# A change to a kernel

A Trainium2 kernel in raw Bass. Each change is traced through the code before it is run; then its result is given, and at the end why.

## The inputs

From the reference program:

~~~python
kernel_name = 'mk_gnn_resnorm_d4_gnn_r8_c5eed4'
~~~

The reference program's inputs, by name, type and shape:

~~~text
x: float32 [6250, 256]
src: int32 [100000]
dst: int32 [100000]
edge_attr_3: float32 [100000, 3]
edge_type_16: int32 [100000]
edge_type_20: int32 [100000]
edge_type_32: int32 [100000]
edge_weight1: float32 [100000, 1]
L0_gnn_bases: float32 [8, 256, 256]
L0_gnn_w_comp: float32 [32, 8]
L1_gnn_weight: float32 [16, 256, 256]
L1_gnn_gate_weight: float32 [16, 256, 1]
L2_gnn_W: float32 [256, 256]
L2_gnn_a_src: float32 [8, 32]
L2_gnn_a_dst: float32 [8, 32]
L2_gnn_edge_W: float32 [256, 3]
L2_gnn_edge_b: float32 [256]
L2_gnn_bias: float32 [256]
L3_gnn_weight: float32 [20, 256, 256]
~~~

## The kernel

This version passes the check below. Parts that the changes do not touch are left out, as marked.

~~~python
from contextlib import ExitStack
import concourse.bass as bass
from concourse import mybir
F32 = mybir.dt.float32
F32R = mybir.dt.float32r
I32 = mybir.dt.int32
U8 = mybir.dt.uint8
BF16 = mybir.dt.bfloat16
ALU = mybir.AluOpType
ACT = mybir.ActivationFunctionType
AX = mybir.AxisListType
P = 128
D = 256
HEADS, HD = 8, 32
HROW = HEADS * (HD + 1)
GROW = HEADS + D
W2C = D + 2 * HEADS
BASES = 8
R0, R1, R3 = 32, 16, 20
BIG = 1.0e30
EPS = 1e-5
G = 8
U = 2 * G
RH = 4
RU = RH * G
FIELDS = 9
DST, SRC, T32, T16, T20, NORM, ATTR = range(7)
def build(nc, x, edges, dst_last, bases, w_compT, w1, gate1T, w2, w2T, a_src, a_dst, edge_wT,
          edge_b, bias2, w3, ident_one, out, stop=None):
    N = out.shape[0]
    NWIN = x.shape[0] // P
    NW1 = -(-N // P)
    TILES = edges.shape[0]
    STEPS = TILES + NW1 - 1
    SLOT = -(-STEPS // NW1)
    KP = -(-STEPS // RU) * RU
    KC = -(-KP // P)
    ITERS = KP // U
    RITERS = KP // RU
    QS = P // HEADS
    QM = KP // QS
    NSC = KP * HEADS
    BLK = 4
    assert NWIN % 2 == 0 and KP + G <= KC * P and KP % QS == 0 and QM % BLK == 0 and KP < 256 * 4 and STEPS <= KP <= SLOT * NW1 and NW1 < 64
    table = nc.dram_tensor("table", (NWIN * P, R0 * D), F32).ap()
    w0_dram = nc.dram_tensor("w0_dram", (R0, D, D), F32).ap()
    attr_dram = nc.dram_tensor("attr_dram", (KC * P, 9, P), BF16).ap()
    place_dram = nc.dram_tensor("place_dram", (KP // G + 1, G * P), BF16).ap()
    rows_dram = nc.dram_tensor("rows_dram", (KP // G, P, G * GROW), F32).ap()
    gat_table = nc.dram_tensor("gat_table", (NW1 * P, GROW), F32).ap()
    table1 = nc.dram_tensor("table1", (NW1 * P, R1 * D), F32).ap()
    x1_dram = nc.dram_tensor("x1_dram", (NW1 * P, D), F32).ap()
    x2_dram = nc.dram_tensor("x2_dram", (NW1 * P, D), F32).ap()
    with ExitStack() as ctx:
# ... lines 55 to 62 left out
        X = sb("X", [P, NWIN, D])
        A, A_r = sb_both("A", [P, 2 * NSC + 16])
        W, W_r = sb_both("W", [P, 2 * NSC])
        dloc = sb("dloc", [P, KP + G])
        norm = sb("norm", [P, KP + G])
        srcf = sb("srcf", [P, KP])
        types = sb("types", [P, 3, KP], U8)
        idx = sb("idx", [P, KP + RU], I32)
        win = sb("win", [1, KP], U8)
# ... lines 72 to 84 left out
        S = sb("S", [P, G, HEADS])
# ... lines 86 to 89 left out
        gate = sb("gate", [P, 2, R1])
        col = sb("col", [P, 8])
        ps = ctx.enter_context(nc.psum_tensor("ps", [P, 8, 512], F32))
        acc = A[:, 0:NWIN * GROW].rearrange("p (w c) -> p w c", c=GROW)
        UNIT = 3 * 512
        WF = 2 * R1 * D
# ... lines 96 to 103 left out
        place = work[:, 1024:2048].bitcast(BF16).rearrange("p (h c) -> p h c", h=2)
        def w_rel(rels, low):
            return W_r[:, low * WHALF:low * WHALF + 2 * rels * D].rearrange("p (c n) -> p c n", c=2)
# ... lines 107 to 109 left out
        gate_w = work[:, 1536:1536 + 2 * R1].rearrange("p (c r) -> p c r", c=2)
# ... lines 111 to 116 left out
        NR = U
        SB = 3
        last_acc = A[:, 0:NWIN * D].rearrange("p (w c) -> p w c", c=D)
        last_marks = W[:, 0:G * P].rearrange("p (s e) -> p s e", e=P)
        ROWS = N - (NW1 - 1) * P
        f_ring = ring[:, 0:NR, 0:D]
        f_halves = W_r[:, WF:WF + 6 * 2 * D].rearrange("p (s t c) -> p s t c", t=2, c=D)
        NH = 6
        f_marks = W[:, WF + 6 * 2 * D:WF + 6 * 2 * D + G * P].rearrange("p (s e) -> p s e", e=P)
        f_high = W_r[:, 0:WF].rearrange("p (c n) -> p c n", c=2)
        f_low = A_r[:, 0:WF].rearrange("p (c n) -> p c n", c=2)
        f_unit = [A[:, WF + v * 2048:WF + (v + 1) * 2048] for v in range(2)]
        f_raw = [A[:, WF + 4096:WF + 4096 + 1024].rearrange("p (c n) -> p c n", c=2), targets1[:, :].rearrange("p (c n) -> p c n", c=2)]
        f_xin = onehot[:, 0:4, :].rearrange("p (u c) e -> p u (c e)", u=2)
        f_xs = onehot[:, 4:8, :].rearrange("p (u c) e -> p u (c e)", u=2)
        e_marks = A[:, 0:G * P].rearrange("p (s e) -> p s e", e=P)
        w2nat = A[:, 1024:1536].rearrange("p (c a) -> p c a", c=2)
        xb = A[:, 1536:2048].rearrange("p (u c) -> p u c", u=2)
        gat_stage = A[:, 2048:2048 + 2 * W2C].rearrange("p (u c) -> p u c", u=2)
# ... lines 136 to 141 stand in the diff
        alphaT = W[:, 0:NSC]
        keyT = W[:, NSC:2 * NSC]
        maxT = W[:, NSC:2 * NSC]
        penalty = A[:, 0:NSC + 1]
        prefix = A[:, NSC + 8:2 * NSC + 8]
        ex = W[:, NSC:2 * NSC].rearrange("p (k h) -> p k h", h=HEADS)
        span = KC * P
        dl_i = A[0:NW1, 0:TILES].bitcast(I32)
        dl_f = A[0:NW1, 800:800 + TILES]
        k_i = A[0:NW1, 1600:1600 + span].bitcast(I32)
        k_f = A[0:NW1, 2500:2500 + span]
        below = A[0:NW1, 3400:3400 + span]
# ... lines 154 to 158 left out
        wB = A[:, 12300:12300 + KP]
# ... lines 160 to 179 left out
        Xflat = X[:, :, :].rearrange("p w c -> p (w c)")
# ... lines 181 to 201 left out
        (q_copied, q_turned, q_xt_high, q_xt_ready, q_bank_full, q_bank_free, q_unit_full,
         q_w_high) = (sem("q_" + n) for n in q_names)
        q_unit_free = [sem(f"q_unit_free{s}") for s in range(4)]
        q_w_low = sem("q_w_low")
        class Pass:
            def __init__(self, weights, rels, r0, total, spare, ahead):
                self.weights, self.rels, self.r0, self.total, self.ahead = weights, rels, r0, total, ahead
                self.banks = rels * D // 512
                self.norms = {R3: 2}.get(total) if not spare else None
                self.unit_banks = [range(0, -(-self.banks // 2)), range(-(-self.banks // 2), self.banks)]
                assert len(self.unit_banks[0]) * 512 <= UNIT and 2 * rels * D <= WHALF and self.banks <= 6
                self.raw = (A[:, 4 * UNIT:4 * UNIT + 2 * rels * D].rearrange("p (c n) -> p c n", c=2)
# ... lines 214 to 225 stand in the diff
         f_bank_free) = (sem("f_" + n) for n in ("w_high", "w_low", "ln", "var", "std", "normed", "turned", "xt_high", "xt_ready",
                                                 "gate_full", "gate_ready", "bank_full", "bank_free"))
        def passes(weights, total, cuts):
            made, r0 = [], total
            for n in reversed(range(len(cuts))):
                r0 -= cuts[n]
                made.insert(0, Pass(weights, cuts[n], r0, total, n > 0, made[0] if made else None))
            assert r0 == 0
            return made
        p0 = passes(w0_dram, R0, (12, 10, 10))
        p3 = passes(w3, R3, (10, 10))
        before = dict.fromkeys(q_names + ("unit_free",), 0)
        for p in p0 + p3:
            p.before = dict(before)
            for n, more in (("copied", NWIN), ("turned", NWIN), ("xt_high", NWIN), ("xt_ready", NWIN), ("w_high", p.banks),
                            ("bank_full", NWIN * p.banks), ("bank_free", (NWIN + 1) * p.banks), ("unit_full", 2 * NWIN),
# ... lines 242 to 250 stand in the diff
        gs_ready = sem("gs_ready")
        (a_targets, a_ones, a_encps, a_relu, a_hd, a_prod, a_red, a_alpha) = (
            sem("a_" + n) for n in ("targets", "ones", "encps", "relu", "hd", "prod", "red", "alpha"))
        a_attr = [sem(f"a_attr{h}") for h in range(2)]
        a_spill = [sem(f"a_spill{h}") for h in range(RH)]
        m_copied, m_turned, m_evac, m_exp, m_back, m_out, m_cols, m_row = (sem("m_" + n) for n in (
            "copied", "turned", "evac", "exp", "back", "out", "cols", "row"))
        b_row = [sem(f"b_row{h}") for h in range(RH)]
        b_exp, b_mult, b_onehot, b_done, b_added = (sem("b_" + n) for n in (
            "exp", "mult", "onehot", "done", "added"))
        def relational(ps_list, walk_):
            return [(part, p) for p in ps_list for part in ("split", "pass")] + [("walk", walk_)]
        PHASES = ([("setup", None), ("weights", p0[0])] + relational(p0, walk0)[:-1] + [("fused", walk0), ("gat", walk1)] +
                  [("scores", None), ("softmax", None),
                   ("gather_sum", None), ("norm", 2)] + relational(p3, walk3)[:-1] + [("last", walk3)])
# ... lines 266 to 276 left out
        def _(sp):
# ... lines 278 to 281 left out
            def setup(_):
                load(dl_i, dst_last.partition_broadcast(NW1))
                sp.wait_ge(u_wsel, 1)
                for i4 in range(4):
                    sp.dma_start(wsel[i4 * BASES:(i4 + 1) * BASES, i4 * R0:(i4 + 1) * R0], w_compT).then_inc(u_wrow, 16)
                for half in range(2):
# ... lines 288 to 293 left out
                    for n in range(4):
                        sp.wait_ge(u_wevac, 16 * half + 4 * n + 4)
                        for i4 in range(4):
                            i0 = i4 * IB + half * HB + n * 8
                            sp.dma_start(w0_dram[:, i0:i0 + 8, :].rearrange("r i o -> r (i o)"),
                                         wout[i4 * R0:(i4 + 1) * R0, n % 2, :]).then_inc(u_wst[n % 2], 16)
# ... lines 300 to 302 left out
                for c in range(KC):
                    n = min(P, KP + G - c * P)
# ... lines 305 to 307 left out
                load(X[:, :, :], x.rearrange("(w p) c -> p w c", p=P))
                sp.wait_ge(u_attr, 32 * KC)
                sp.wait_ge(loaded, seen[0])
            def load_raw(ps_):
                for c in range(2):
                    load(ps_.raw[:, c, :].rearrange("p (r o) -> p r o", o=D),
                         ps_.weights[ps_.r0:ps_.r0 + ps_.rels, c * P:(c + 1) * P, :].rearrange("r p o -> p r o"))
# ... lines 315 to 317 left out
            def store_table(ps_):
                if ps_.ahead is not None:
                    load_raw(ps_.ahead)
                rows = ps_.table.rearrange("(w p c) -> w p c", p=P, c=ps_.total * D)
                with sp.Fori(0, NWIN // 2) as i:
                    for u in range(2):
                        for v in range(2):
                            s, banks = 2 * u + v, ps_.unit_banks[v]
                            c0 = ps_.r0 * D + banks[0] * 512
                            sp.wait_ge(q_unit_full, i * 4 + (s + 1 + ps_.before["unit_full"]))
                            sp.dma_start(rows[bass.ds(i * 2 + u, 1), :, c0:c0 + len(banks) * 512].squeeze(0),
                                         stage[:, s, 0:len(banks) * 512]).then_inc(q_unit_free[s], 16)
# ... lines 330 to 354 left out
            def norm_loads(layer):
                if layer == 2:
                    load_raw(p3[0])
                    sp.wait_ge(loaded, seen[0])
            def fused_transfers(_):
                tab = walk1.table.rearrange("(w p c) -> w p c", p=P, c=R1 * D)
# ... lines 361 to 371 left out
                def store_unit(q, v):
                    sp.wait_ge(f_bank_free, 8 * q + 4 * v + 4)
# ... lines 374 to 423 left out
            def spill(_):
                sp.wait_ge(a_ones, 1)
                def attributes(i, h):
# ... lines 427 to 429 left out
                    sp.dma_start(place[:, h % 2, :], place_dram[bass.ds(i * RH + h, 1)].squeeze(0).partition_broadcast(P)).then_inc(a_attr[h % 2], 16)
# ... lines 431 to 440 left out
            def take_up(_):
                load(X[:, 0:NW1, :], x2_dram.rearrange("(w p) c -> w p c", p=P).rearrange("w p c -> p w c"))
# ... lines 443 to 449 left out
            def last_stores(wk):
                full = out[0:(NW1 - 1) * P, :].rearrange("(w p) c -> p w c", p=P)
                for p in range(NW1):
# ... lines 453 to 456 left out
                    sp.dma_start(out[bass.ds(at * P, ROWS), :], X[0:ROWS, bass.ds(at, 1), :].squeeze(1)).then_inc(stored, 16)
                sp.dma_start(full[ROWS:P], X[ROWS:P, 0:NW1 - 1, :]).then_inc(stored, 16)
# ... lines 459 to 462 left out
        def _(pool):
# ... lines 464 to 471 left out
                pool.memset(ident[:, :], 0.0).then_inc(u_ident, 1)
                pool.wait_ge(u_ident, 1)
                pool.affine_select(out=ident[:, :], in_=ident[:, :], compare_op=ALU.not_equal, fill=1.0,
                                   base=0, pattern=[[-1, P]], channel_multiplier=1).then_inc(u_ident, 1)
                pool.wait_ge(u_tile, 1)
                for c in range(KC):
                    pool.indirect_dma_start(out=rec[:, c, :, :].rearrange("p f e -> p (f e)").bitcast(I32), out_offset=None,
                                            in_=edges.rearrange("t f e -> t (f e)"),
                                            in_offset=bass.IndirectOffsetOnAxis(ap=tile_i[:, c:c + 1], axis=0)).then_inc(u_rec, 16)
                pool.wait_ge(u_rec, 16 * KC)
            def fused_gathers(wk):
                src = wk.table.rearrange("(a o) -> a o", o=D)
# ... lines 484 to 490 stand in the diff
                with pool.Fori(0, RITERS) as i:
                    for h, place_ in enumerate(score_rows):
                        pool.wait_ge(gs_ready, i * RH + (h + 1))
                        pool.wait_ge(a_spill[h], i * 16 + 16)
                        pool.sem_inc(claimed, 1)
                        for j in range(G):
                            pool.indirect_dma_start(out=place_[:, j, :], out_offset=None, in_=gat_table,
                                                    in_offset=bass.IndirectOffsetOnAxis(ap=ix[:, h, j:j + 1], axis=0)
                                                    ).then_inc(got_half[h], 16)
            def weigh(_):
                with pool.Fori(0, RITERS) as i:
                    for h, half in enumerate(sum_rows):
                        rows = half[:, :, HEADS:GROW].rearrange("p k (h d) -> p k h d", d=HD)
                        pool.wait_ge(b_exp, i * RH + (h + 1))
                        pool.tensor_tensor(rows, rows, half[:, :, 0:HEADS].unsqueeze(3).to_broadcast([P, G, HEADS, HD]),
# ... lines 506 to 508 left out
        def _(dve):
            done = [0]
            def ch(ins):
                ins.then_inc(dve_done, 1)
                done[0] += 1
                dve.wait_ge(dve_done, done[0])
            def setup(_):
# ... lines 516 to 524 left out
                ch(dve.tensor_scalar(junk, dl_f, w128_f, 0.0, ALU.is_lt, ALU.add, accum_out=below_count))
                ch(dve.scalar_tensor_tensor(first_step, w128_f, 1.0 / P, below_count, ALU.mult, ALU.add))
                ch(dve.tensor_scalar(end2, w128_f, float(P), None, ALU.add))
                ch(dve.tensor_scalar(junk, dl_f, end2, 0.0, ALU.is_lt, ALU.add, accum_out=next_count))
                ch(dve.scalar_tensor_tensor(count, next_count, 1.0, below_count, ALU.add, ALU.subtract))
                ch(dve.tensor_scalar(place2[:, 1:2], w128_f, 1.0 / P, None, ALU.mult))
                ch(dve.scalar_tensor_tensor(key, count, 64.0, place2[:, 1:2], ALU.mult, ALU.add))
# ... lines 532 to 537 left out
                ch(dve.tensor_scalar(before_it, ps[0:NW1, 3, 0:NW1], key, 0.0, ALU.is_lt, ALU.add, accum_out=rank))
                ch(dve.tensor_tensor(counts_before, before_it, ps[0:NW1, 3, 64:64 + NW1], ALU.mult))
                ch(dve.tensor_reduce(first2, counts_before, AX.X, ALU.add))
                ch(dve.tensor_tensor(end2, first2, count, ALU.add))
# ... lines 542 to 548 left out
                for c in range(2):
                    n = min(span // 2, KP - c * (span // 2))
# ... lines 551 to 554 left out
                ch(dve.tensor_tensor(tile_f, ps[:, 2, 0:2 * KC].rearrange("p (c t) -> p c t", t=2)[:, :, 0], step_f, ALU.add))
# ... lines 556 to 561 left out
                for f in range(6):
                    for c in range(KC):
                        m, n = f * KC + c, min(P, KP - c * P)
# ... lines 565 to 578 left out
                ch(dve.scalar_tensor_tensor(dloc[:, 0:KP], wB, -float(P), dloc[:, 0:KP], ALU.mult, ALU.add))
                ch(dve.memset(dloc[:, STEPS:KP + G], -1.0))
                ch(dve.memset(norm[:, KP:KP + G], 0.0))
                ch(dve.memset(idx[:, KP:KP + RU], 0.0))
            def split(ps_):
                for b in range(ps_.banks):
                    bank = slice(b * 512, (b + 1) * 512)
                    low = w_rel(ps_.rels, 1)[:, :, bank]
                    dve.wait_ge(q_w_high, b + (1 + ps_.before["w_high"]))
                    dve.tensor_tensor(low, ps_.raw[:, :, bank], w_rel(ps_.rels, 0)[:, :, bank].bitcast(F32), ALU.subtract).then_inc(q_w_low, 1)
            def copies(ps_):
                def to_place(window, u):
# ... lines 591 to 593 left out
                    else:
                        dve.tensor_copy(xs[:, u, :], X[:, bass.ds(window, 1), :].squeeze(1)).then_inc(q_copied, 1)
# ... lines 596 to 609 left out
            def window_registers(i, h):
                _, regs = nc.values_load_multi_w_load_instructions(
                    win[0:1, bass.ds(i * U + h * G, G)], engines=[dve.engine], min_val=0, max_val=NWIN - 1,
                    skip_runtime_bounds_check_because="a step's window counts windows that have begun, at most all of them")
                return regs
            def steps(width, weighed, onehot_ready, step_done, added, granted):
# ... lines 616 to 620 left out
                with dve.Fori(0, ITERS) as i:
                    for h in range(2):
                        regs = window_registers(i, h)
                        for j in range(G):
                            dve.wait_ge(step_done, i * U + (h * G + j + 1 + granted))
                            build(bass.ds(i * U + (h * G + j + G), 1), j)
                            dve.wait_ge(added, i * U + (h * G + j + G))
                            a = acc[:, bass.ds(regs[j], 1), 0:width].squeeze(1)
                            dve.tensor_tensor(a, a, ps[:, j, 0:width], ALU.add).then_inc(added, 1)
                dve.wait_ge(added, KP + G)
                dve.wait_ge(onehot_ready, KP + G)
            def register_of(table_, k, most):
                _, (reg,) = nc.values_load_multi_w_load_instructions(
                    table_[0:1, k:k + 1], engines=[dve.engine], min_val=0, max_val=most,
                    skip_runtime_bounds_check_because="the place of a window, one of all")
                return reg
            def row_norm(wk, stage_, p, j, acc_):
                g = stage_ * NW1 + p
                h = f_xin[:, g % 2, :]
                if j == 1:
# ... lines 641 to 643 left out
                    dve.wait_ge(wk.added, min(KP, SLOT * (p + 1)))
                    dve.scalar_tensor_tensor(h, acc_[:, bass.ds(at, 1), :].squeeze(1), 0.0, h if stage_ < 2 else X[:, bass.ds(at, 1), :].squeeze(1),
                                             ALU.max, ALU.add).then_inc(f_ln, 1)
                if j == 2:
                    dve.wait_ge(f_ln, 3 * g + 1)
                    dve.bn_stats(row6[:, g % 2, :], h).then_inc(f_ln, 1)
                if j == 3:
                    dve.wait_ge(f_ln, 3 * g + 2)
                    dve.bn_aggr(moments[:, g % 2, 0:2], row6[:, g % 2, :]).then_inc(f_var, 1)
                if j == 6:
                    dve.wait_ge(f_std, g + 1)
                    dve.reciprocal(moments[:, g % 2, 3:4], moments[:, g % 2, 2:3]).then_inc(f_ln, 1)
            def normalise_row(g):
                if g >= 2:
                    dve.wait_ge(f_x_out[g % 2], 16 * (g // 2))
                    dve.wait_ge(f_turned, g - 1)
# ... lines 660 to 666 stand in the diff
                for k in range(G):
                    mark(k)
                window = register_of(win, 0, NWIN - 1)
                for k in range(NW1 + 1):
                    for j in range(SLOT):
                        s = k * SLOT + j
# ... lines 673 to 685 stand in the diff
            def fused(wk):
                ch(dve.scalar_tensor_tensor(idx[:, 0:KP], srcf[:, :], float(wk.rels), types[:, wk.tcol, :], ALU.mult, ALU.add))
                dve.sem_inc(wk.ix_ready, 1)
                ch(dve.memset(X[:, :, :], 0.0))
                for b in range(8):
                    bank = slice(b * 512, (b + 1) * 512)
                    dve.wait_ge(f_w_high, b + 1)
                    dve.tensor_tensor(f_low[:, :, bank], f_raw[b % 2], f_high[:, :, bank].bitcast(F32), ALU.subtract).then_inc(f_w_low, 1)
                def turned(p):
# ... lines 695 to 701 stand in the diff
                    dve.wait_ge(f_xt_high, p + 1)
                    dve.tensor_tensor(xt_low[:, p % 2, :, :], turned(p), xt_high[:, p % 2, :, :].bitcast(F32), ALU.subtract).then_inc(f_xt_ready, 1)
                def rows(k, j):
                    p = k - 1
                    row_norm(wk, 0, p, j, X)
                    if j == 7:
                        normalise_row(p)
                    if j == 13:
# ... lines 710 to 716 stand in the diff
                dve.sem_inc(wk.ix_ready, 1)
                ch(dve.memset(small[:, :], 0.0))
                ch(dve.memset(enc_w[:, :], 0.0))
                dve.sem_inc(z_zero, 1)
                ch(dve.memset(X[:, :, :], 0.0))
                def bias_part(p):
                    g = NW1 + p
                    dve.wait_ge(f_normed, g + 1)
                    dve.wait_ge(f_x_out[g % 2], 16 * (g // 2))
                    dve.tensor_tensor(xb[:, g % 2, :], f_xs[:, g % 2, :], bias_row, ALU.add).then_inc(g_biased, 1)
                def xt_part(p):
                    if p >= 2:
                        dve.wait_ge(g_out, p - 1)
                    dve.wait_ge(f_turned, NW1 + p + 1)
                    dve.tensor_copy(xt[:, p % 2, :, :], ps[:, SB1, 0:D].rearrange("p (c n) -> p c n", c=2)).then_inc(g_xt, 1)
                def rows(k, j):
                    p = k - 1
                    if k == 1 and j == 0:
                        heads()
                    row_norm(wk, 1, p, j, X)
                    if j == 7:
                        normalise_row(NW1 + p)
                    if j == 8:
# ... lines 740 to 746 stand in the diff
                dve.sem_inc(wk.ix_ready, 1)
                ch(dve.memset(A[:, 0:NWIN * D], 0.0))
                def rows(k, j):
                    p = k - 1
                    g = 2 * NW1 + p
                    row_norm(wk, 2, p, j, last_acc)
                    if j == 7:
                        at = register_of(order, p, NW1 - 1)
# ... lines 755 to 761 stand in the diff
                dve.tensor_scalar(row if to is None else to, row, stat[:, 0, bass.ds(window, 1)],
                                  stat[:, 2, bass.ds(window, 1)], ALU.subtract, ALU.mult).then_inc(done_, 1)
            def residual_norm(layer):
                mean, var, rstd = stat[:, 0, :], stat[:, 1, :], stat[:, 2, :]
                if layer == 2:
                    a = acc[:, :, HEADS:GROW]
                    ch(dve.tensor_scalar(acc[:, :, 0:HEADS], acc[:, :, 0:HEADS], 1e-10, None, ALU.max))
                    ch(dve.reciprocal(acc[:, :, 0:HEADS], acc[:, :, 0:HEADS]))
                    ah = a.rearrange("p w (h d) -> p w h d", d=HD)
                    ch(dve.tensor_tensor(ah, ah, acc[:, :, 0:HEADS].unsqueeze(3).to_broadcast([P, NWIN, HEADS, HD]), ALU.mult))
                    ch(dve.tensor_tensor(X[:, :, :], a, X[:, :, :], ALU.add))
                with dve.Fori(0, NWIN // 2) as i:
                    for u in range(2):
                        dve.bn_stats(row_stats[:, bass.ds(i * 2 + u, 1), :].squeeze(1),
                                     X[:, bass.ds(i * 2 + u, 1), :].squeeze(1)).then_inc(ln_stats, 1)
                dve.wait_ge(ln_stats, NWIN * (layer - 1))
                mean_e, dev_e, mean_o, dev_o = (row_stats[:, :, n] for n in (1, 2, 4, 5))
                ch(dve.tensor_tensor(mean, mean_e, mean_o, ALU.add))
# ... lines 780 to 782 left out
                ch(dve.tensor_tensor(var, dev_e, dev_o, ALU.add))
                ch(dve.scalar_tensor_tensor(var, rstd, D / 4.0, var, ALU.mult, ALU.add))
                ch(dve.tensor_scalar(var, var, 1.0 / D, EPS, ALU.mult, ALU.add))
# ... lines 786 to 802 left out
            def scores(_):
                ch(dve.tensor_copy(idx[:, 0:KP], srcf[:, :]))
# ... lines 805 to 814 left out
                def target_matrices(i, h):
                    dve.wait_ge(a_attr[h % 2], i * (64 * RH // 2) + (h // 2 * 64 + 64))
                    dve.tensor_scalar(targets[h % 2], place[:, h % 2, :], col[:, 7:8], None, ALU.is_equal).then_inc(a_targets, 1)
                target_matrices(0, 0)
                with dve.Fori(0, RITERS) as i:
                    for h in range(RH):
                        def reduce_pair(n, q):
# ... lines 822 to 824 left out
                            dve.tensor_reduce(S[:, 2 * q:2 * q + 2, :], prod[:, q % 2].rearrange("p e (h d) -> p e h d", d=HD + 1),
                                              AX.X, ALU.add).then_inc(a_red, 1)
# ... lines 827 to 840 left out
                        dve.tensor_tensor(alpha[:, bass.ds(i * RU + h * G, G), :], S[:, :, :],
                                          score_rows[h][:, :, 0:HEADS], ALU.add).then_inc(a_alpha, 1)
# ... lines 843 to 845 left out
            def softmax(_):
                ch(dve.memset(X[:, NW1:NWIN, :], 0.0))
# ... lines 848 to 850 left out
                dv = dloc[:, 0:KP].rearrange("p (q m) -> p q m", q=QS)
                with dve.Fori(0, QM // BLK) as i:
                    dve.wait_ge(m_turned, i + 1)
                    for b in range(BLK):
# ... lines 855 to 857 left out
                        ins = dve.tensor_copy(key, dv[:, :, bass.ds(i * BLK + b, 1)].to_broadcast([P, QS, HEADS]))
                    ins.then_inc(m_copied, 1)
# ... lines 860 to 862 left out
                ch(dve.tensor_reduce(col[:, 0:1], penalty[:, 1:NSC], AX.X, ALU.min))
# ... lines 864 to 866 left out
                ch(dve.tensor_tensor_scan(prefix, penalty[:, 0:NSC], alphaT, -BIG, ALU.add, ALU.max))
# ... lines 868 to 875 left out
                ch(dve.tensor_scalar(link, link, -1.0, BIG, ALU.add, ALU.mult))
# ... lines 877 to 881 left out
                def carries(lnk, ends, rev, out_row):
                    ch(dve.tensor_tensor(pen_q, lnk, whole, ALU.add))
# ... lines 884 to 887 left out
                    ch(dve.tensor_tensor_scan(c_hq, a_hq, b_hq, -BIG, ALU.add, ALU.max))
# ... lines 889 to 901 left out
                ch(dve.tensor_tensor_scan(prefix, penalty[:, 0:NSC], alphaT, col[:, 6:7], ALU.add, ALU.max))
                ch(dve.tensor_tensor_scan(maxT[:, ::-1], penalty[:, 1:NSC + 1][:, ::-1], prefix[:, ::-1], -BIG, ALU.add, ALU.max))
# ... lines 904 to 911 left out
                ch(dve.tensor_tensor_scan(maxT[:, ::-1], penalty[:, 1:NSC + 1][:, ::-1], prefix[:, ::-1], col[:, 6:7], ALU.add, ALU.max))
# ... lines 913 to 916 left out
                with dve.Fori(0, QM // BLK) as i:
                    dve.wait_ge(m_back, i + 2)
                    for b in range(BLK):
                        ins = dve.tensor_copy(exq[:, :, bass.ds(i * BLK + b, 1), :].squeeze(2),
                                              ps[:, 2, b * P:(b + 1) * P].rearrange("p (q h) -> p q h", h=HEADS))
                    ins.then_inc(m_out, 1)
# ... lines 923 to 929 left out
        def _(act):
# ... lines 931 to 937 left out
            def split(ps_):
                for b in range(ps_.banks):
                    bank = slice(b * 512, (b + 1) * 512)
                    act.activation(w_rel(ps_.rels, 0)[:, :, bank], ps_.raw[:, :, bank], ACT.Copy).then_inc(q_w_high, 1)
            def evacuate(ps_):
                act.sem_inc(q_bank_free, ps_.banks)
                for s in range(4):
                    act.sem_inc(q_unit_free[s], 16)
                with act.Fori(0, NWIN // 2) as i:
                    for u in range(2):
                        for v in range(2):
                            s = 2 * u + v
                            act.wait_ge(q_unit_free[s], i * 16 + (16 + ps_.before["unit_free"]))
                            for k, b in enumerate(ps_.unit_banks[v]):
                                dst = stage[:, s, k * 512:(k + 1) * 512]
                                act.wait_ge(q_bank_full, i * (2 * ps_.banks) + (u * ps_.banks + b + 1 + ps_.before["bank_full"]))
                                act.activation(dst, ps[:, b, :], ACT.Copy).then_inc(q_bank_free, 1)
                            act.wait_ge(q_bank_free, i * (2 * ps_.banks) + ((u + 1) * ps_.banks + ps_.unit_banks[v][-1] + 1 + ps_.before["bank_free"]))
# ... lines 956 to 958 left out
                act.activation(moments[:, g % 2, 2:3], moments[:, g % 2, 1:2], ACT.Sqrt, bias=eps[:, :]).then_inc(f_std, 1)
            def fused_copies(wk):
                for b in range(8):
                    bank = slice(b * 512, (b + 1) * 512)
                    act.wait_ge(f_raw_in[b % 2], 32 * (b // 2 + 1))
                    act.activation(f_high[:, :, bank], f_raw[b % 2], ACT.Copy).then_inc(f_w_high, 1)
                def gates_of(q):
                    act.wait_ge(f_gate_full, q + 1)
                    act.activation(gate[:, q % 2, :], ps[:, SB, D:D + R1], ACT.Sigmoid).then_inc(f_gate_ready, 1)
                def evacuate_bank(q, b):
                    v = b // 4
                    if b % 4 == 0 and q >= 1:
# ... lines 971 to 977 stand in the diff
                                             ACT.Copy, scale=gate[:, q % 2, 2 * b + i:2 * b + i + 1])
                    ins.then_inc(f_bank_free, 1)
                for k in range(NW1 + 2):
                    p, q = k - 1, k - 2
                    for j in range(SLOT):
                        if 0 <= p < NW1 and j == 5:
# ... lines 984 to 991 stand in the diff
                    deviation(2 * NW1 + p)
            def std(layer):
                act.wait_ge(ln_var, layer - 1)
                act.activation(stat[:, 2, :], stat[:, 1, :], ACT.Sqrt).then_inc(ln_std, 1)
            def gat_copies(wk):
                for p in range(NW1):
                    _, (at,) = nc.values_load_multi_w_load_instructions(
                        order[0:1, p:p + 1], engines=[act.engine], min_val=0, max_val=NW1 - 1,
                        skip_runtime_bounds_check_because="the order is a permutation of the windows")
                    deviation(NW1 + p)
                    act.wait_ge(g_out, p + 1)
                    if p >= 2:
                        act.wait_ge(g_stored[p % 2], 16 * (p // 2))
                    bank = ps[:, SB1 + 1 + p % 2, :]
# ... lines 1006 to 1037 left out
        def _(pe):
# ... lines 1039 to 1063 left out
            def products(ps_):
                high, low = w_rel(ps_.rels, 0), w_rel(ps_.rels, 1)
                def turn_window(n, u):
                    pe.wait_ge(q_copied, n + (1 + ps_.before["copied"]))
                    for c in range(2):
                        ins = pe.transpose(ps[:, 6 + u, c * P:(c + 1) * P], xs[:, u, c * P:(c + 1) * P], ident[:, :])
                    ins.then_inc(q_turned, 1)
                def body(i, more):
                    for u in range(2):
                        pe.wait_ge(q_xt_ready, i * 2 + (u + 1 + ps_.before["xt_ready"]))
                        for b in range(ps_.banks):
                            pe.wait_ge(q_bank_free, i * (2 * ps_.banks) + (u * ps_.banks + b + 1 + ps_.before["bank_free"]))
                            terms = [(xt_high, high, c) for c in range(2)] + [(xt_high, low, c) for c in range(2)] + [(xt_low, high, c) for c in range(2)]
                            for n, (rows, w, c) in enumerate(terms):
                                ins = pe.matmul(ps[:, b, :], rows[:, u, c, :], w[:, c, b * 512:(b + 1) * 512],
                                                start=(n == 0), stop=(n == len(terms) - 1))
                            ins.then_inc(q_bank_full, 1)
                        if more:
                            turn_window(i * 2 + (u + 2), u)
                for u in range(2):
                    turn_window(u, u)
# ... lines 1085 to 1096 stand in the diff
                        pe.wait_ge(f_gate_ready, p)
                    pe.wait_ge(f_normed, p + 1)
                    for c in range(2):
                        ins = pe.transpose(ps[:, SB, c * P:(c + 1) * P], f_xs[:, p % 2, c * P:(c + 1) * P], ident[:, :])
                    ins.then_inc(f_turned, 1)
                def gate_products(q):
                    pe.wait_ge(f_xt_ready, q + 1)
                    for n in range(4):
                        ins = pe.matmul(ps[:, SB, D:D + R1], (xt_high, xt_low)[n // 2][:, q % 2, n % 2, :].bitcast(F32), gate_w[:, n % 2, :],
                                        start=(n == 0), stop=(n == 3))
# ... lines 1107 to 1136 stand in the diff
                    for c in range(2):
                        for k in range(2):
                            ins = pe.matmul(ps[:, 7, 16 * c:16 * c + 16], w2nat[:, k, c * P:(c + 1) * P], small[:, 16 * k:16 * k + 16],
                                            start=(k == 0), stop=(k == 1))
                        ins.then_inc(z_ps, 1)
                def turn_row(p):
                    g = NW1 + p
                    if p >= 1:
                        pe.wait_ge(g_xt, p)
                    pe.wait_ge(f_normed, g + 1)
                    for c in range(2):
                        ins = pe.transpose(ps[:, SB1, c * P:(c + 1) * P], f_xs[:, g % 2, c * P:(c + 1) * P], ident[:, :])
                    ins.then_inc(f_turned, 1)
                def out_row(p):
                    if p == 0:
                        pe.wait_ge(g_moved, 1)
                    if p >= 2:
                        pe.wait_ge(g_row, p - 1)
                        pe.wait_ge(g_hbuf, 2 * (p - 1))
                    pe.wait_ge(g_xt, p + 1)
                    for c in range(2):
                        ins = pe.matmul(ps[:, SB1 + 1 + p % 2, 0:W2C], xt[:, p % 2, c, :], w2ext[:, c, :], start=(c == 0), stop=(c == 1))
                    ins.then_inc(g_out, 1)
                for k in range(NW1 + 1):
                    p = k - 1
# ... lines 1162 to 1168 stand in the diff
                            turn_row(p)
                        if p >= 0 and j == 15:
                            out_row(p)
            def scores(_):
                pe.sem_inc(a_hd, G)
                targets = [onehot, targets1[:, :].rearrange("p (k e) -> p k e", e=P)]
                with pe.Fori(0, RITERS) as i:
                    for h in range(RH):
                        _, regs = nc.values_load_multi_w_load_instructions(
                            win[0:1, bass.ds(i * RU + h * G, G)], engines=[pe.engine], min_val=0, max_val=NWIN - 1,
                            skip_runtime_bounds_check_because="a step's window counts windows that have begun, at most all of them")
                        pe.wait_ge(a_attr[h % 2], i * (64 * RH // 2) + (h // 2 * 64 + 64))
                        for q in range(4):
                            n, e = i * (2 * G) + (h * 4 + q), q % 2
                            pe.wait_ge(a_relu, n + 1)
                            for k in range(2):
                                j = 2 * q + k
                                ins = pe.matmul(ps[:, 2 * e + k, 0:HROW], attrT[:, h % 2, j * P:(j + 1) * P], enc_b[:, :], start=True, stop=True)
                            ins.then_inc(a_encps, 1)
# ... lines 1188 to 1190 left out
                            for k in range(2):
                                j = 2 * q + k
                                ins = pe.matmul(ps[:, 4 + 2 * e + k, 0:HROW], targets[h % 2][:, j, :], hbuf[:, bass.ds(regs[j], 1), :].squeeze(1),
                                                start=True, stop=True)
                            ins.then_inc(a_hd, 1)
            def softmax(_):
                with pe.Fori(0, QM // BLK) as i:
                    pe.wait_ge(m_copied, i + 1)
                    pe.wait_ge(m_evac, i * 2 + 2)
                    for b in range(BLK):
                        pe.transpose(ps[:, 0, b * P:(b + 1) * P], work[:, b * P:(b + 1) * P], ident[:, :])
                        ins = pe.transpose(ps[:, 1, b * P:(b + 1) * P], work[:, 512 + b * P:512 + (b + 1) * P], ident[:, :])
                    ins.then_inc(m_turned, 1)
                one = ident[0:1, 0:1]
                for r in range(2):
                    pe.wait_ge(m_cols, 2 * r + 1)
                    for n in ((0, 1, 2, 3) if r == 0 else (3,)):
                        k = n if r == 0 else 0
                        ins = pe.transpose(ps[0:1, 0, k * P:(k + 1) * P], col[:, n:n + 1], ident[:, :])
                    ins.then_inc(m_row, 1)
                    pe.wait_ge(m_cols, 2 * r + 2)
                    for k, n in (((0, 4), (1, 5), (2, 7)) if r == 0 else ((0, 7),)):
                        ins = pe.transpose(ps[:, 1, k:k + 1], rowv(n, 1), one)
                    ins.then_inc(m_row, 1)
                with pe.Fori(0, QM // BLK) as i:
                    pe.wait_ge(m_exp, i + 1)
                    pe.wait_ge(m_out, i + 1)
                    for b in range(BLK):
                        ins = pe.transpose(ps[:, 2, b * P:(b + 1) * P], work[:, b * P:(b + 1) * P], ident[:, :])
                    ins.then_inc(m_back, 1)
# ... lines 1221 to 1262 left out
~~~

## The check

Each version is built for the chip and then run in the instruction-level simulator with its race detector on. The run must end, and the outputs must be finite and agree with the reference within bounds. A version can fail by a data race, a semaphore race, a deadlock, NaN or inf, wrong values, a read of memory that it has not written, or a refusal by the build. The simulator fills memory that was never written with NaN and refuses most reads of bytes that still belong to an earlier tile.

## Change 1, to the kernel above

~~~diff
--- before.py
+++ after.py
@@ -136,6 +136,7 @@
         bias_row = A[:, 2600:2600 + D]
         part, rest = A[0:96, 3000:3000 + HROW // 2].bitcast(BF16), A[0:96, 3200:3200 + HROW]
         SB1 = 4
+        GROUP0, GROUP1 = 3, 4
         assert 2048 + 2 * W2C <= 2600
         assert 8 * 512 == R1 * D and WF + 6 * 2 * D + G * P <= 2 * NSC and WF + 4096 + 1024 <= 2 * NSC + 16
         assert NSC + 1280 + 4 * HROW <= 2 * NSC - U * GROW and U * GROW <= NSC
@@ -214,12 +215,18 @@
                             if spare else W[:, WHALF:WHALF + 2 * rels * D].rearrange("p (c n) -> p c n", c=2))
                 self.table = table.rearrange("n c -> (n c)")[0:NWIN * P * total * D]
         class Walk:
-            def __init__(self, name, rounds, rels, tcol, table_):
+            def __init__(self, name, rounds, rels, tcol, table_, group):
+                self.group = group
                 self.rounds, self.rels, self.tcol, self.table = rounds, rels, tcol, table_
                 self.ix_ready, self.onehot_ready, self.step_done, self.added = (
                     sem(f"{name}_{n}") for n in ("ix_ready", "onehot_ready", "step_done", "added"))
             def arrived(self, i):
                 return 16 * (self.rounds + i + 1)
+            def finished(self, s):
+                return s // self.group + 1
+            def place(self, s):
+                slot = s % (2 * self.group)
+                return ps[:, slot // 2, slot % 2 * D:(slot % 2 + 1) * D]
         f_gate_in = sem("f_gate_in")
         f_x_in, f_x_out, f_raw_in, f_unit_free = ([sem(f"f_{n}{u}") for u in range(2)] for n in ("x_in", "x_out", "raw_in", "unit_free"))
         (f_w_high, f_w_low, f_ln, f_var, f_std, f_normed, f_turned, f_xt_high, f_xt_ready, f_gate_full, f_gate_ready, f_bank_full,
@@ -242,9 +249,9 @@
                             ("unit_free", 16 * (NWIN // 2) + 16)):
                 before[n] += more
         NRR = KP // NR
-        walk0 = Walk("s0", 0, R0, 0, p0[0].table)
-        walk1 = Walk("s1", NRR, R1, 1, table1.rearrange("n c -> (n c)"))
-        walk3 = Walk("s3", 2 * NRR, R3, 2, p3[0].table)
+        walk0 = Walk("s0", 0, R0, 0, p0[0].table, GROUP0)
+        walk1 = Walk("s1", NRR, R1, 1, table1.rearrange("n c -> (n c)"), GROUP1)
+        walk3 = Walk("s3", 2 * NRR, R3, 2, p3[0].table, GROUP1)
         g_loaded, g_xt, g_out, g_row, g_hbuf, g_biased, g_moved = (sem("g_" + n) for n in (
             "loaded", "xt", "out", "row", "hbuf", "biased", "moved"))
         g_stored = [sem(f"g_stored{u}") for u in range(2)]
@@ -484,7 +491,7 @@
                 pool.wait_ge(wk.ix_ready, 1)
                 for s in range(KP):
                     if s >= NR:
-                        pool.wait_ge(wk.step_done, s - NR + 1)
+                        pool.wait_ge(wk.step_done, wk.finished(s - NR))
                     pool.indirect_dma_start(out=f_ring[:, s % NR, :], out_offset=None, in_=src,
                                             in_offset=bass.IndirectOffsetOnAxis(ap=idx[:, s:s + 1], axis=0)).then_inc(got[s % NR], 16)
             def scores(_):
@@ -660,7 +667,7 @@
                 dve.wait_ge(f_ln, 3 * g + 3)
                 dve.tensor_scalar(f_xs[:, g % 2, :], f_xin[:, g % 2, :], moments[:, g % 2, 0:1], moments[:, g % 2, 3:4],
                                   ALU.subtract, ALU.mult).then_inc(f_normed, 1)
-            def fused_steps(wk, acc_, marks_, banks, rows):
+            def fused_steps(wk, acc_, marks_, rows):
                 def mark(k):
                     return dve.tensor_scalar(marks_[:, k % G, :], iota[:, :], dloc[:, k:k + 1], norm[:, k:k + 1], ALU.is_equal,
                                              ALU.mult).then_inc(wk.onehot_ready, 1)
@@ -673,13 +680,13 @@
                         if s < KP:
                             if s + 1 < KP:
                                 window_next = register_of(win, s + 1, NWIN - 1)
-                            dve.wait_ge(wk.step_done, s + 1)
+                            dve.wait_ge(wk.step_done, wk.finished(s))
                             if s + G < KP:
                                 mark(s + G)
                             if s:
                                 dve.wait_ge(wk.added, s)
                             a = acc_[:, bass.ds(window, 1), :].squeeze(1)
-                            dve.tensor_tensor(a, a, ps[:, s % banks, 0:D], ALU.add).then_inc(wk.added, 1)
+                            dve.tensor_tensor(a, a, wk.place(s), ALU.add).then_inc(wk.added, 1)
                             window = window_next
                         if k >= 1:
                             rows(k, j)
@@ -695,7 +702,7 @@
                     return ps[:, SB, 0:D].rearrange("p (c n) -> p c n", c=2)
                 def xt_high_part(p):
                     if p >= 2:
-                        dve.wait_ge(f_bank_full, 8 * (p - 1))
+                        dve.wait_ge(f_bank_full, 4 * (p - 1))
                     dve.wait_ge(f_turned, p + 1)
                     dve.tensor_copy(xt_high[:, p % 2, :, :], turned(p)).then_inc(f_xt_high, 1)
                 def xt_low_part(p):
@@ -710,7 +717,7 @@
                         xt_high_part(p)
                     if j == 14:
                         xt_low_part(p)
-                fused_steps(wk, X, f_marks, SB, rows)
+                fused_steps(wk, X, f_marks, rows)
                 dve.wait_ge(f_xt_ready, NW1)
             def gat(wk):
                 ch(dve.scalar_tensor_tensor(idx[:, 0:KP], srcf[:, :], float(wk.rels), types[:, wk.tcol, :], ALU.mult, ALU.add))
@@ -740,7 +747,7 @@
                         bias_part(p)
                     if j == 12:
                         xt_part(p)
-                fused_steps(wk, X, e_marks, SB1, rows)
+                fused_steps(wk, X, e_marks, rows)
                 dve.wait_ge(g_xt, NW1)
             def last(wk):
                 ch(dve.scalar_tensor_tensor(idx[:, 0:KP], srcf[:, :], float(wk.rels), types[:, wk.tcol, :], ALU.mult, ALU.add))
@@ -755,7 +762,7 @@
                         dve.wait_ge(f_ln, 3 * g + 3)
                         dve.tensor_scalar(X[:, bass.ds(at, 1), :].squeeze(1), f_xin[:, g % 2, :], moments[:, g % 2, 0:1], moments[:, g % 2, 3:4],
                                           ALU.subtract, ALU.mult).then_inc(f_normed, 1)
-                fused_steps(wk, last_acc, last_marks, SB1, rows)
+                fused_steps(wk, last_acc, last_marks, rows)
                 dve.wait_ge(f_normed, 3 * NW1)
             def normalise(window, to=None, done_=ln_normed):
                 row = X[:, bass.ds(window, 1), :].squeeze(1)
@@ -971,7 +978,7 @@
                         act.wait_ge(f_unit_free[v], 16 * q)
                     if b == 0:
                         act.wait_ge(f_gate_ready, q + 1)
-                    act.wait_ge(f_bank_full, 8 * q + b + 1)
+                    act.wait_ge(f_bank_full, 4 * q + b // 2 + 1)
                     bank = ps[:, SB + 1 + b % 4, :]
                     for i in range(2):
                         ins = act.activation(f_unit[v][:, (b % 4) * 512 + i * D:(b % 4) * 512 + (i + 1) * D], bank[:, i * D:(i + 1) * D],
@@ -984,8 +991,8 @@
                             deviation(p)
                         if q >= 0 and j == 1:
                             gates_of(q)
-                        if q >= 0 and j >= 2 and j % 2 == 0:
-                            evacuate_bank(q, j // 2 - 1)
+                        if q >= 0 and j % 4 in (2, 3):
+                            evacuate_bank(q, j // 4 * 2 + j % 2)
                 act.wait_ge(f_bank_free, 8 * NW1)
             def last_deviations(_):
                 for p in range(NW1):
@@ -1085,12 +1092,14 @@
                 with pe.Fori(0, NWIN // 2 - 1) as i:
                     body(i, True)
                 body(NWIN // 2 - 1, False)
-            def step(wk, s, marks_, banks):
+            def step(wk, s, marks_):
                 pe.wait_ge(wk.onehot_ready, s + 1)
                 pe.wait_ge(got[s % NR], wk.arrived(s // NR))
-                if s >= banks:
-                    pe.wait_ge(wk.added, s - banks + 1)
-                pe.matmul(ps[:, s % banks, 0:D], marks_[:, s % G, :], f_ring[:, s % NR, :], start=True, stop=True).then_inc(wk.step_done, 1)
+                if s >= 2 * wk.group and s % wk.group == 0:
+                    pe.wait_ge(wk.added, s - wk.group)
+                ins = pe.matmul(wk.place(s), marks_[:, s % G, :], f_ring[:, s % NR, :], start=True, stop=True)
+                if s % wk.group == wk.group - 1 or s == KP - 1:
+                    ins.then_inc(wk.step_done, 1)
             def fused_products(wk):
                 def turn_row(p):
                     if p >= 1:
@@ -1107,30 +1116,31 @@
                     ins.then_inc(f_gate_full, 1)
                 def bank_products(q, b):
                     m = 8 * q + b
-                    if m >= 4:
-                        pe.wait_ge(f_bank_free, m - 3)
+                    if m >= 4 and b % 2 == 0:
+                        pe.wait_ge(f_bank_free, m - 2)
                     terms = [(xt_high, f_high, c) for c in range(2)] + [(xt_high, f_low, c) for c in range(2)] + [(xt_low, f_high, c) for c in range(2)]
                     for n, (rows, w, c) in enumerate(terms):
                         ins = pe.matmul(ps[:, SB + 1 + b % 4, :], rows[:, q % 2, c, :], w[:, c, b * 512:(b + 1) * 512],
                                         start=(n == 0), stop=(n == len(terms) - 1))
-                    ins.then_inc(f_bank_full, 1)
+                    if b % 2:
+                        ins.then_inc(f_bank_full, 1)
                 for k in range(NW1 + 2):
                     p, q = k - 1, k - 2
                     for j in range(SLOT):
                         s = k * SLOT + j
                         if s < KP:
-                            step(wk, s, f_marks, SB)
+                            step(wk, s, f_marks)
                         if q >= 0 and j == 0:
                             pe.wait_ge(f_gate_in, 16)
                             pe.wait_ge(f_w_low, 8)
                             gate_products(q)
-                        if q >= 0 and j % 2 == 1:
-                            bank_products(q, j // 2)
+                        if q >= 0 and j % 4 in (2, 3):
+                            bank_products(q, j // 4 * 2 + j % 2)
                         if 0 <= p < NW1 and j == 10:
                             turn_row(p)
             def last_products(wk):
                 for s in range(KP):
-                    step(wk, s, last_marks, SB1)
+                    step(wk, s, last_marks)
             def gat_products(wk):
                 def head_vectors():
                     pe.wait_ge(g_loaded, head_count[0])
@@ -1162,7 +1172,7 @@
                     for j in range(SLOT):
                         s = k * SLOT + j
                         if s < KP:
-                            step(wk, s, e_marks, SB1)
+                            step(wk, s, e_marks)
                         if k == 0 and j == 8:
                             head_vectors()
                         if p >= 0 and j == 10:
~~~

### Trace

1. The diff, hunk by hunk.
 - Adds `GROUP0, GROUP1 = 3, 4`.
 - `Walk` gains `group`, `finished(s)` (a `step_done` value) and `place(s)` (half a PSUM bank).
 - walk0 gets group 3; walk1 and walk3 get group 4.
 - Pool: `step_done` wait before a ring slot is refilled.
 - DVE `fused_steps`: drops `banks`, waits `finished(s)`, reads `wk.place(s)`.
 - DVE `xt_high_part`: `f_bank_full` goes from 8 to 4 per row.
 - Three calls of `fused_steps` change signature.
 - ACT: `f_bank_full` by pairs, evacuations at j%4 in (2, 3).
 - PE `step`: `added` wait once per group, `step_done` increment once per group.
 - PE `bank_products`: waits on even b, increments on odd b, new j positions; the `step` callers change.

2. Names and shapes. Each `Walk` construction passes six arguments. Every printed call of `step` and `fused_steps` drops the bank count. `place` returns `[P, 256]` fp32: columns 0:256 or 256:512 of one bank, 1 KiB, so no matmul crosses a bank. PE writes it and DVE reads it as its only PSUM input, which both engines may do.

3. Counting of `step_done`. For group 3, s=0,1,2 all need value 1, incremented by s=2; s=3,4,5 need 2, incremented by s=5. For a middle trip, s=31 lies in group 10 and needs 11, incremented by s=32. At the end, `s == KP - 1` supplies the increment of a partial group, and a full last group meets the same `or` only once. KP is a multiple of 32, so group 4 ends evenly. The Trainium skill states that matmuls complete in program order, so the increment on the last matmul covers the earlier ones. The counts agree.

4. Reuse of a half bank. Walk0 has six slots. At s=6, PE waits `added >= 3`, and s=0,1,2 are added; slots 0,1,2 may be rewritten. At s=9 it waits for 6, freeing slots 3,4,5. Group 4: s=8 waits 4, s=12 waits 8. At byte level no slot is overwritten before its read.

5. Marks and ring. `mark(s+G)` overwrites mark slot s%8 after `finished(s)`, when matmul s is complete. PE at s needs `mark(s)`, traced after DVE waits for the group of s-8; for s=8, group 3, that is the group ending at s=2. Even group 4 asks only for s=3. Gather 16 waits for `finished(0)`, slot 0's reader. Neither creates a cycle.

6. Could the later group completion deadlock the rows? SLOT must be 17: the old ACT schedule reached b=7 at j=16, and the old PE would reach b=8 at j=17. In `fused`, `turn_row` at j=10 needs `normalise_row` at DVE j=7; step j=7 needs PE at most through j=9. In `gat`, group 4 could need PE through j=10, but `step` precedes `turn_row` within j=10. `out_row` at j=15 needs DVE's j=12, whose group ends by j=15, again issued just before. `gate_products` at j=0 needs `xt_low_part` at j=14, whose group ends by j=16. All of these close, the two in `gat` exactly.

7. Pairs of table banks. The new schedule gives j=2,3,6,7,10,11,14,15 → b=0 to 7; j=16 gives none. PE at m=4 waits `f_bank_free >= 2`, covering m=0,1, the users of the banks of m=4,5. At m=6 it waits 4; at m=8 it waits 6. ACT for b=0,1 waits 4q+1, incremented by b=1; b=6,7 wait 4q+4. `deviation(p)` at ACT j=5 follows evacuations 0 and 1, issued by PE by j=3, and DVE needs `f_std` only at j=6. For PE b=6, ACT must pass `deviation`, whose input comes from DVE j=3. No cycle arises.

8. `xt_high_part(p)` waits `4 * (p - 1)`: for p=2 that is 4, all eight banks of q=0, the last reader of buffer 0. For p=3 it is 8. The count is exact, and the gate products precede these matmuls in PE order.

9. Bank sharing between groups: do two engines ever meet in one bank? For group 4, slots 0–3 lie in banks 0 and 1, slots 4–7 in banks 2 and 3, so `added` separates whole banks. For group 3, slots by `slot // 2` are 0→bank 0, 1→bank 0, 2→bank 1 low, 3→bank 1 high, 4→bank 2, 5→bank 2. Slot 2 belongs to the first group and slot 3 to the second, yet both are in bank 1.

10. What orders step 2's read against step 3's matmul? DVE waits `step_done >= 1` and reads `ps[:, 1, 0:256]`. PE at s=3 waits `onehot_ready >= 4`, met by the eight marks made before the loop, and `got[3]`, a gather that needs no `step_done` since 3 < 16. `if s >= 2 * wk.group and s % wk.group == 0` is false at 3, so there is no `added` wait. PE may write `ps[:, 1, 256:512]` while DVE reads the low half. DVE's wait orders its read only after s=2, not before or after s=3.

11. Does the steady state close it? At s=6, PE waits `added >= 3`; s=8 (slot 2, bank 1 low) has no further `added` wait. DVE's read of s=3 (bank 1 high) comes after `step_done >= 2`. `onehot_ready >= 9` at s=8 is supplied by `mark(8)`, issued in DVE's step 0, before read 3. Nothing separates them. At s=9, `added >= 6` says nothing of read 8. The overlap recurs throughout walk0.

12. Does the disjointness of columns help? The Trainium skill's PSUM page says that a TensorE write and a VectorE read of one bank × quadrant collide even at disjoint columns, and that guarding is by bank × quadrant. Both accesses span 128 partitions. The unchanged code guards in that way: `pe.wait_ge(f_gate_ready, p)` precedes transposes into columns 0:D of bank SB while ACT's gate sits in D:D+R1. The former `s % banks` gave every step in flight its own bank.

13. Weighing. Step counts, reuse, pairs and row schedules hold, and since each step's matmul is a group of its own, `start=True` clearing bank bits spoils no sum. The remaining fault is bank 1 in the fused walk, with PE's step 3 against DVE's read of step 2 unordered from the first group on. The forecast is a PSUM bank conflict reported as a data race; the residual doubt is how coarsely the detector treats disjoint halves.

Verdict before the run: it fails with a data race (chance of passing: 10 in 100).

### Result

The version failed with a data race.

~~~text
PsumBankConflict: PSUM bank conflict (core 0): DVE READ(ps) and the earlier PE WRITE(ps) both use PSUM bank 1, partitions 0-31, and nothing orders them: the earlier instruction is PE instruction #5190 and engine DVE is only synchronized with PE instructions through #5189.
Prior Instruction I-55872 :  PE Matmult wait:S[got3]>=16 out=[dt.float32@ps_set+768:[[4096, 128], [1, 256]]] in=[dt.float32@ring_set+792:[[4224, 128], [1, 256]], dt.float32@W_set+11648:[[13312, 128], [1, 128]]] start_tensor_calc=True stop_tensor_calc=True tile_size=(128, 128) tile_position=(0, 0) 
Current Instruction I-13998 : DVE TensorTensor out=[dt.float32@X_set:R[DVE_tmp_14003][[12800, 128], [1, 256]]] in=[dt.float32@X_set:R[DVE_tmp_14003][[12800, 128], [1, 256]], dt.float32@ps_set+512:[[4096, 128], [1, 256]]] op=AluOpType.add  update:S[s0_added]++1
~~~

## Why change 1 failed

Another version passed the same check. Against the failing version:

~~~diff
--- before.py
+++ after.py
@@ -136,7 +136,7 @@
         bias_row = A[:, 2600:2600 + D]
         part, rest = A[0:96, 3000:3000 + HROW // 2].bitcast(BF16), A[0:96, 3200:3200 + HROW]
         SB1 = 4
-        GROUP0, GROUP1 = 3, 4
+        GROUP0, GROUP1 = (2, 3), (4, 2)
         assert 2048 + 2 * W2C <= 2600
         assert 8 * 512 == R1 * D and WF + 6 * 2 * D + G * P <= 2 * NSC and WF + 4096 + 1024 <= 2 * NSC + 16
         assert NSC + 1280 + 4 * HROW <= 2 * NSC - U * GROW and U * GROW <= NSC
@@ -216,7 +216,7 @@
                 self.table = table.rearrange("n c -> (n c)")[0:NWIN * P * total * D]
         class Walk:
             def __init__(self, name, rounds, rels, tcol, table_, group):
-                self.group = group
+                self.group, self.spaces = group
                 self.rounds, self.rels, self.tcol, self.table = rounds, rels, tcol, table_
                 self.ix_ready, self.onehot_ready, self.step_done, self.added = (
                     sem(f"{name}_{n}") for n in ("ix_ready", "onehot_ready", "step_done", "added"))
@@ -225,7 +225,7 @@
             def finished(self, s):
                 return s // self.group + 1
             def place(self, s):
-                slot = s % (2 * self.group)
+                slot = s % (self.spaces * self.group)
                 return ps[:, slot // 2, slot % 2 * D:(slot % 2 + 1) * D]
         f_gate_in = sem("f_gate_in")
         f_x_in, f_x_out, f_raw_in, f_unit_free = ([sem(f"f_{n}{u}") for u in range(2)] for n in ("x_in", "x_out", "raw_in", "unit_free"))
@@ -1095,8 +1095,8 @@
             def step(wk, s, marks_):
                 pe.wait_ge(wk.onehot_ready, s + 1)
                 pe.wait_ge(got[s % NR], wk.arrived(s // NR))
-                if s >= 2 * wk.group and s % wk.group == 0:
-                    pe.wait_ge(wk.added, s - wk.group)
+                if s >= wk.spaces * wk.group and s % wk.group == 0:
+                    pe.wait_ge(wk.added, s - (wk.spaces - 1) * wk.group)
                 ins = pe.matmul(wk.place(s), marks_[:, s % G, :], f_ring[:, s % NR, :], start=True, stop=True)
                 if s % wk.group == wk.group - 1 or s == KP - 1:
                     ins.then_inc(wk.step_done, 1)
~~~

`GROUP0` is 3, and `place` puts two slots in each bank by `slot // 2`. Slot 2 is bank 1 low and slot 3 is bank 1 high, but they belong to different groups.

The message names this pair. The DVE instruction I-13998 reads `ps_set+512`, slot 2. The PE matmul I-55872 writes `ps_set+768`, slot 3; its `S[got3]>=16` makes it step 3.

`step_done` reaches 1 on the matmul of s=2 (#5189), which is as far as DVE is synchronized, and #5190 is the next. In the other direction, `if s >= 2 * wk.group` skips the `added` wait at s=3. Before the change `s % banks`, with the `added` wait, gave each step in flight a whole bank.

The deciding rule is in the message and on the Trainium skill's PSUM page: guard by bank × quadrant, disjoint columns included.

The repair is a cure. `(2, 3)` makes each group exactly one bank, `self.spaces * self.group` gives three of them, and `wk.added, s - (wk.spaces - 1) * wk.group` demands 2 at s=6, so the bank's reads are over before it is rewritten. Walk1 and walk3 keep their waits.

A chip would be exposed too, though not run: by that page an overlap raises `PSUM_COLLISION` (1004), and colliding reads mostly get wrong data.

The trace in hindsight. Steps 9 and 10 decided it: they name bank 1, the read of step 2 and the matmul of step 3, the very pair in the message. Step 11's recurrence recounts correctly: s=8 takes slot 2, and the last `added` wait, at s=6, asks for 3, while the read of s=3 is the fourth add. The result settles the doubt of step 13 about disjoint halves, since the checker reports by bank and 32 partitions. Step 6's SLOT of 17 is inferred from the old schedules and rests on no printed shape. The row and bank-pair schedules of steps 6 to 8 are unchanged in the version that passed.

To carry over. When PSUM outputs are packed two to a bank and handed over in groups, check that no bank holds slots of two groups, because byte-disjoint halves still conflict between TensorE and VectorE; an odd group size splits a bank.
